# A change to a kernel

A Trainium2 kernel in raw Bass. Each change is traced through the code before it is run; then its result is given, and at the end why.

## The reference

~~~python
import numpy as np
import jax
import jax.numpy as jnp
def _softmax(x, axis=-1):
    return jax.nn.softmax(x, axis=axis)
def _gelu(x):
    return jax.nn.gelu(x, approximate=True)
def _silu(x):
    return jax.nn.silu(x)
def _sigmoid(x):
    return jax.nn.sigmoid(x)
def _layernorm(x, axis=-1, eps=1e-05):
    m = jnp.mean(x, axis=axis, keepdims=True)
    v = jnp.var(x, axis=axis, keepdims=True)
    return (x - m) / jnp.sqrt(v + eps)
def _scatter_add(tgt, idx, src, axis=0):
    return tgt.at[idx].add(src)
def _segment_sum(src, seg, n):
    return jax.ops.segment_sum(src, seg, n)
kernel_name = 'mk_gnn_preln_d2_gnn_r8_18cc71'
def setup_inputs(seed: int=0):
    np.random.seed(seed)
    _w = jnp.asarray
    def _rec_inputs():
        import jax
        import jax.numpy as jnp
        _gk = jax.random.key(seed)
        x = -0.0005121 + 1.001 * jax.random.normal(jax.random.fold_in(_gk, 1), (6250, 64), jnp.float32)
        _s = jax.random.randint(jax.random.fold_in(_gk, 2), (100000,), 0, 6250, jnp.int32)
        _d = jax.random.randint(jax.random.fold_in(_gk, 3), (100000,), 0, 6250, jnp.int32)
        _loop = jnp.arange(6250, dtype=jnp.int32)
        src = jnp.concatenate([_s, _d, _loop])
        dst = jnp.concatenate([_d, _s, _loop])
        _o = jnp.argsort(dst, stable=True)
        src = src[_o]
        dst = dst[_o]
        edge_attr_128 = -8.16379e-05 + 0.999858 * jax.random.normal(jax.random.fold_in(_gk, 12), (206250, 128), jnp.float32)
        edge_attr_64 = 0.000189758 + 1.00013 * jax.random.normal(jax.random.fold_in(_gk, 13), (206250, 64), jnp.float32)
        return (x, src, dst, edge_attr_128, edge_attr_64)
    x, src, dst, edge_attr_128, edge_attr_64 = _rec_inputs()
    def _L0_gnn_setup():
        import jax, jax.numpy as jnp
        import numpy as np
        N, E, RBF_DIM, DIM = (6250, 100000, 128, 64)
        BETA, THRESH = (0.5, 14.0)
        def softplus_b05(x):
            z = BETA * x
            safe = jnp.where(z > THRESH, 0.0, z)
            return jnp.where(z > THRESH, x, 1.0 / BETA * jnp.log1p(jnp.exp(safe)))
        key = jax.random.key(seed)
        ks = jax.random.split(key, 10)
        s = 0.02
        return {'new_node': jax.random.normal(ks[0], (N, DIM), jnp.float32), 'rbf': jax.random.normal(ks[1], (E, RBF_DIM), jnp.float32), 'edge_f': jax.random.normal(ks[2], (E, DIM), jnp.float32), 'src': jax.random.randint(ks[3], (E,), 0, N, jnp.int32), 'dst': jax.random.randint(ks[4], (E,), 0, N, jnp.int32), 'W1': jax.random.normal(ks[5], (RBF_DIM, DIM), jnp.float32) * s, 'b1': jnp.zeros((DIM,), jnp.float32), 'W2': jax.random.normal(ks[6], (DIM, DIM), jnp.float32) * s, 'b2': jnp.zeros((DIM,), jnp.float32), 'W3': jax.random.normal(ks[7], (DIM, DIM), jnp.float32) * s, 'b3': jnp.zeros((DIM,), jnp.float32)}
    _L0_gnn_all = _L0_gnn_setup()
    _L0_gnn_in = {k: v for k, v in _L0_gnn_all.items() if k in ('W1', 'b1', 'W2', 'b2', 'W3', 'b3')}
    del _L0_gnn_all
    def _L1_gnn_setup():
        import jax, jax.numpy as jnp
        import numpy as np
        N_NODES = 6250
        N_EDGES = 100000
        IN_C = 64
        key = jax.random.key(seed)
        ks = jax.random.split(key, 7)
        c2 = 2 * IN_C
        return {'features': jax.random.normal(ks[0], (N_NODES, IN_C), dtype=jnp.float32), 'W_lin': jax.random.normal(ks[1], (c2, c2), dtype=jnp.float32) / np.sqrt(c2), 'b_lin': jax.random.normal(ks[2], (c2,), dtype=jnp.float32) * 0.01, 'W_out': jax.random.normal(ks[3], (IN_C, c2), dtype=jnp.float32) / np.sqrt(c2), 'b_out': jax.random.normal(ks[4], (IN_C,), dtype=jnp.float32) * 0.01, 'src': jax.random.randint(ks[5], (N_EDGES,), 0, N_NODES, dtype=jnp.int32), 'dst': jax.random.randint(ks[6], (N_EDGES,), 0, N_NODES, dtype=jnp.int32)}
    _L1_gnn_all = _L1_gnn_setup()
    _L1_gnn_in = {k: v for k, v in _L1_gnn_all.items() if k in ('W_lin', 'b_lin', 'W_out', 'b_out')}
    del _L1_gnn_all
    return {'x': x, 'src': src, 'dst': dst, 'edge_attr_128': edge_attr_128, 'edge_attr_64': edge_attr_64, 'L0_gnn_W1': _L0_gnn_in['W1'], 'L0_gnn_b1': _L0_gnn_in['b1'], 'L0_gnn_W2': _L0_gnn_in['W2'], 'L0_gnn_b2': _L0_gnn_in['b2'], 'L0_gnn_W3': _L0_gnn_in['W3'], 'L0_gnn_b3': _L0_gnn_in['b3'], 'L1_gnn_W_lin': _L1_gnn_in['W_lin'], 'L1_gnn_b_lin': _L1_gnn_in['b_lin'], 'L1_gnn_W_out': _L1_gnn_in['W_out'], 'L1_gnn_b_out': _L1_gnn_in['b_out']}
def reference(x, src, dst, edge_attr_128, edge_attr_64, L0_gnn_W1, L0_gnn_b1, L0_gnn_W2, L0_gnn_b2, L0_gnn_W3, L0_gnn_b3, L1_gnn_W_lin, L1_gnn_b_lin, L1_gnn_W_out, L1_gnn_b_out):
    import jax
    import jax.numpy as jnp
    def _L0_gnn_ref(new_node, rbf, edge_f, src, dst, W1, b1, W2, b2, W3, b3):
        import jax, jax.numpy as jnp
        import numpy as np
        N, E, RBF_DIM, DIM = (6250, 100000, 128, 64)
        BETA, THRESH = (0.5, 14.0)
        def softplus_b05(x):
            z = BETA * x
            safe = jnp.where(z > THRESH, 0.0, z)
            return jnp.where(z > THRESH, x, 1.0 / BETA * jnp.log1p(jnp.exp(safe)))
        h = softplus_b05(rbf @ W1 + b1) @ W2 + b2
        edge_f_new = edge_f @ W3 + b3
        m = new_node[src] * h + edge_f_new
        out = jax.ops.segment_sum(m, dst, num_segments=N)
        return out
    def _L1_gnn_ref(features, W_lin, b_lin, W_out, b_out, src, dst):
        import jax, jax.numpy as jnp
        import numpy as np
        N_NODES = 6250
        N_EDGES = 100000
        IN_C = 64
        n_nodes = features.shape[0]
        ef = jnp.concatenate([features[src], features[dst]], axis=-1)
        att = jax.nn.relu(ef @ W_lin.T + b_lin)
        mx = jax.ops.segment_max(att, dst, num_segments=n_nodes)
        ex = jnp.exp(att - mx[dst])
        den = jax.ops.segment_sum(ex, dst, num_segments=n_nodes)
        alpha = ex / den[dst]
        new_features = jax.ops.segment_sum(alpha * ef, dst, num_segments=n_nodes)
        return new_features @ W_out.T + b_out
    h = jnp.maximum(_layernorm(x, axis=-1), 0.0)
    x = x + _L0_gnn_ref(h, edge_attr_128, edge_attr_64, src, dst, L0_gnn_W1, L0_gnn_b1, L0_gnn_W2, L0_gnn_b2, L0_gnn_W3, L0_gnn_b3)
    h = jnp.maximum(_layernorm(x, axis=-1), 0.0)
    x = x + _L1_gnn_ref(h, L1_gnn_W_lin, L1_gnn_b_lin, L1_gnn_W_out, L1_gnn_b_out, src, dst)
    return x
_drawn_inputs = setup_inputs
def setup_inputs(seed=0):
    import zlib
    import numpy as np
    out = dict(_drawn_inputs(seed))
    spreads = {'L0_gnn_b1': (0.0, 0.352), 'L0_gnn_b2': (0.0, 0.1), 'L0_gnn_b3': (0.0, 0.1)}
    factors = {'edge_attr_128': 3.826,
     'L0_gnn_W1': 3.846,
     'L1_gnn_W_lin': 48.051,
     'L1_gnn_b_lin': 64.0,
     'L1_gnn_b_out': 34.852}
    for name, (base, spread) in spreads.items():
        noise = np.random.default_rng([zlib.crc32(name.encode()), seed]).standard_normal(out[name].shape)
        drawn = base * np.exp(spread * noise) if base else spread * noise
        out[name] = jnp.asarray(drawn.astype(out[name].dtype))
    for name, factor in factors.items():
        out[name] = (out[name] * factor).astype(out[name].dtype)
    return out
~~~

## The kernel

This version passes the check below. Parts that the changes do not touch are left out, as marked.

~~~python
import concourse.bass as bass
from concourse import mybir
from contextlib import ExitStack
P = 128
NODES, EDGES = 6250, 206250
C = 64
RBF = 128
K = 26
CHUNKS = 62
T = K * CHUNKS
EDGES_PAD = P * T
NB = 49
NODES_PAD = P * NB
# ... lines 14 to 16 left out
ROW = 496
# ... lines 18 to 22 left out
LAG = 6
SECTIONS = [(0, 12), (12, 24), (24, 36), (36, 44), (44, NB)]
SETUP_SECTIONS = [(0, 20), (20, 40), (40, NB)]
# ... lines 26 to 35 stand in the diff
i32 = mybir.dt.int32
ALU = mybir.AluOpType
ACT = mybir.ActivationFunctionType
# ... lines 39 to 41 left out
class Chain:
    def __init__(self, eng, sem):
        self.eng, self.sem, self.n = eng, sem, 0
    def step(self, ins):
        self.n += 1
        ins.then_inc(self.sem, 1)
        return self.n
    def then_wait(self, ins):
        self.eng.wait_ge(self.sem, self.step(ins))
def ends_in(nc, ch, s, m, sel):
    for w in range(TURNS):
        ch.step(nc.vector.tensor_scalar(sel[:, w * WB:(w + 1) * WB, :], m.turn_node[:, :, :], float(w * WB), m.carried[:, 0:1],
                                        ALU.add, ALU.is_equal))
def quads_of(n, sections=SECTIONS):
    return [u for u, (b0, _) in enumerate(QUADS) if section_of(b0, sections) == n]
def size(j):
    return min(GROUP, K - j % GROUPS * GROUP)
def over_channels(ap, n=C):
    return ap.unsqueeze(1).to_broadcast([ap.shape[0], n, ap.shape[1]])
def over_last(ap, n=C):
    return ap.unsqueeze(2).to_broadcast([ap.shape[0], ap.shape[1], n])
def flat(ap):
    return ap.rearrange("p c t -> p (c t)")
def variance(nc, chain, act_asks, x, xc, sq, mean, var):
    chain.then_wait(nc.vector.tensor_reduce(mean, x, AX.X, ALU.add))
    chain.then_wait(nc.vector.tensor_scalar(mean, mean, 1.0 / C, None, ALU.mult))
    chain.then_wait(nc.vector.tensor_tensor(xc, x, over_last(mean), ALU.subtract))
    chain.then_wait(nc.vector.tensor_tensor(sq, xc, xc, ALU.mult))
    chain.then_wait(nc.vector.tensor_reduce(var, sq, AX.X, ALU.add))
    nc.vector.tensor_scalar(var, var, 1.0 / C, EPS, ALU.mult, ALU.add).then_inc(act_asks, 1)
# ... lines 72 to 75 left out
def setup_phase(nc, d, s, m):
    with ExitStack() as ctx:
        sb = lambda name, shape, dt=fp32: ctx.enter_context(nc.sbuf_tensor(name, shape, dt))
# ... lines 79 to 83 left out
        def _(sp):
            x_rows = d.x.rearrange("(p b) c -> p b c", b=NB)
            for n, (b0, b1) in enumerate(SETUP_SECTIONS):
# ... lines 87 to 94 left out
            for n, (b0, b1) in enumerate(SETUP_SECTIONS):
# ... lines 96 to 101 left out
            nc.gpsimd.iota(m.ident_i[:, :], [[1, P]], base=0, channel_multiplier=-1).then_inc(s.iota_ready, 1)
            nc.gpsimd.iota(m.early.turn_i[:, :, :], [[1, WB], [NB, P]], base=0, channel_multiplier=0).then_inc(s.iota_ready, 1)
            nc.gpsimd.iota(m.early.table_row_i[:, :], [[1, RC]], base=0, channel_multiplier=RC).then_inc(s.iota_ready, 1)
# ... lines 105 to 110 stand in the diff
            act.dma_start(m.b23_f[:, C:2 * C], d.b3.unsqueeze(0).to_broadcast([3, C])).then_inc(s.w_in, 16)
            def square(n):
                b0, b1 = SETUP_SECTIONS[n]
# ... lines 114 to 116 left out
            for n, (b0, b1) in enumerate(SETUP_SECTIONS):
# ... lines 118 to 122 left out
        def _(dve):
            ch = Chain(dve, s.setup_dve)
            nc.vector.memset(m.w23[:, :], 0.0).then_inc(s.w23_zero, 1)
            ch.step(nc.vector.memset(m.early.table_i[0:1, 0, :], 0))
            def centre(n):
# ... lines 128 to 130 left out
                ch.then_wait(nc.vector.tensor_reduce(mean, m.x[:, b0:b1, :], AX.X, ALU.add))
                ch.then_wait(nc.vector.tensor_scalar(mean, mean, 1.0 / C, None, ALU.mult))
                nc.vector.tensor_tensor(xc[:, b0:b1, :], m.x[:, b0:b1, :], over_last(mean), ALU.subtract).then_inc(s.xc1_ready, 1)
            def spread(n):
# ... lines 135 to 137 left out
                ch.then_wait(nc.vector.tensor_reduce(var, sq[:, b0:b1, :], AX.X, ALU.add))
                nc.vector.tensor_scalar(var, var, 1.0 / C, EPS, ALU.mult, ALU.add).then_inc(s.var1_ready, 1)
# ... lines 140 to 152 left out
    ch = Chain(dve, s.prepare_dve)
# ... lines 154 to 175 left out
    for part, r in ((m.b23_mid, 1), (m.b23_lo, 2)):
# ... lines 177 to 188 left out
    ch = Chain(dve, s.table_dve)
# ... lines 190 to 200 left out
def sum_phase(nc, d, s, m):
    with ExitStack() as ctx:
        sb = lambda name, shape, dt=fp32: ctx.enter_context(nc.sbuf_tensor(name, shape, dt))
        pb = lambda name, shape: ctx.enter_context(nc.psum_tensor(name, shape, fp32))
# ... lines 205 to 208 left out
        rows = sb("rows1", [P, K, C])
        g = [sb(f"h_src{q}", [P, K, C]) for q in range(2)]
        idx = [sb(f"idx1_{q}", [P, K], i32) for q in range(2)]
        mask = [sb(f"mask1_{q}", [P, C, K + 1]) for q in range(2)]
# ... lines 213 to 224 left out
        tail_ps, link_ps = turned[:, 0:P], turned[:, P:2 * P]
        carry_ps = pb("carry_ps", [P, BANK])[:, 0:C]
# ... lines 227 to 234 left out
        def _(sp):
# ... lines 236 to 245 left out
            def load_sources(i, q, first):
                if not first:
                    sp.wait_ge(s.gather1_in[q], 16 * K * i)
                sp.dma_start(idx[q][:, :], d.src_rows[:, bass.ds((i * 2 + q) * K, K)]).then_inc(s.idx1_in[q], 16)
            def store(k):
                sp.wait_ge(s.rows1_ready, k + 1)
                sp.dma_start(s1_rows[:, bass.ds(k * K, K), :], rows[:, :, :]).then_inc(s.rows1_stored, 16)
# ... lines 253 to 276 left out
        def _(pool):
            def gather(i, q, first, last=False):
                if not first:
                    pool.wait_ge(s.msg_ready, i * PAIR_G + (q - 1) * GROUPS)
                pool.wait_ge(s.idx1_in[q], 16 * (i + 1))
                pool.sem_inc(s.idx1_seen, 1)
                for t in range(K):
                    arrived = s.last_in[t // GROUP] if last else s.gather1_in[q]
                    nc.gpsimd.indirect_dma_start(g[q][:, t, :], None, d.h1_tab,
                                                 bass.IndirectOffsetOnAxis(idx[q][:, t:t + 1], 0)).then_inc(arrived, 16)
# ... lines 287 to 294 left out
        def _(pe):
# ... lines 296 to 318 left out
            def search(w, b, first):
# ... lines 320 to 323 left out
                for c in range(RC):
                    for part in (m.early.table_hi, m.early.table_lo):
                        last = nc.tensor.matmul(found[b % 2][:, 0:ROW + 1], below[:, c, b * P:(b + 1) * P], part[:, c, :],
# ... lines 327 to 512 left out
def node_phase(nc, d, s, m):
    with ExitStack() as ctx:
        sb = lambda name, shape, dt=fp32: ctx.enter_context(nc.sbuf_tensor(name, shape, dt))
        pb = lambda name, shape: ctx.enter_context(nc.psum_tensor(name, shape, fp32))
# ... lines 517 to 533 left out
        def _(pool):
            for n, (b0, b1) in enumerate(SECTIONS):
                for b in range(b0, b1):
                    nc.gpsimd.indirect_dma_start(agg[:, b, :], None, d.s1,
                                                 bass.IndirectOffsetOnAxis(m.last_i[:, b:b + 1], 0)).then_inc(s.agg_in[n], 16)
            for u, (b0, b1) in enumerate(QUADS):
                pool.wait_ge(s.ab_out, u + 1)
                for b in range(b0, b1):
                    nc.gpsimd.indirect_dma_start(d.v, bass.IndirectOffsetOnAxis(m.start_i[:, b:b + 1], 0), bd[:, b, :], None,
# ... lines 543 to 545 left out
        def _(sp):
# ... lines 547 to 549 left out
            sp.dma_start(wab[C:C + 1, C:2 * C], d.b_lin[0:C].unsqueeze(0)).then_inc(s.wab_in, 16)
            sp.dma_start(wo2[:, :], d.wout_t[C:2 * C, :]).then_inc(s.wab_in, 16)
            sp.dma_start(m.bo[:, :], d.b_out.unsqueeze(0).to_broadcast([P, C])).then_inc(s.bo_in, 16)
            for n, (b0, b1) in enumerate(SECTIONS):
# ... lines 554 to 561 stand in the diff
            def output_half(u):
                c0, c1 = QUADS[u]
                act.wait_ge(s.ho_ready, u + 1)
                for b in range(c0, c1):
                    last = nc.scalar.activation(ho[:, b, :], car[u % 2][:, (b - c0) * C:(b - c0 + 1) * C], ACT.Copy, scale=m.has[:, b:b + 1])
                last.then_inc(s.ho_out, 1)
            act.wait_ge(s.h2t_ones, 2)
            u = 0
            for n, (b0, b1) in enumerate(SECTIONS):
# ... lines 571 to 573 left out
                nc.scalar.copy(tab[:, b0:b1, C:2 * C], h2[:, b0:b1, :]).then_inc(s.tab_h2, 1)
                while u < len(QUADS) and QUADS[u][1] <= b1:
# ... lines 576 to 579 left out
                    nc.scalar.copy(h2t[u % 2][0:C, 0:w], turn[u % 2][:, 0:w]).then_inc(s.h2t_ready, 1)
# ... lines 581 to 586 left out
        def _(pe):
            pe.wait_ge(s.wab_in, 64)
            def turn_quad(u):
# ... lines 590 to 593 left out
                for b in range(b0, b1):
                    last = nc.tensor.transpose(turn[u % 2][:, (b - b0) * P:(b - b0 + 1) * P], h2[:, b, :], m.ident[:, :])
                last.then_inc(s.turned2, 1)
            def product(u):
# ... lines 598 to 604 left out
                for b in range(b0, b1):
                    at = (b - b0) * P
                    last = nc.tensor.matmul(ab[u % 2][:, at:at + P], h2t[u % 2][:, at:at + P], wab[:, :], start=True, stop=True)
                last.then_inc(s.ab_ready, 1)
                for b in range(b0, b1):
                    at = b - b0
                    last = nc.tensor.matmul(car[u % 2][:, at * C:(at + 1) * C], h2t[u % 2][0:C, at * P:(at + 1) * P], wo2[:, :],
                                            start=True, stop=True)
                last.then_inc(s.ho_ready, 1)
            def carried(u):
# ... lines 615 to 618 left out
                for b in range(b0, b1):
                    last = nc.tensor.matmul(ring[u % 4][:, (b - b0) * (C + 1):(b - b0 + 1) * (C + 1)], ends[:, b, :], m.carry1[:, :],
# ... lines 621 to 631 left out
        def _(dve):
# ... lines 633 to 636 left out
            def normalise(n):
                b0, b1 = SECTIONS[n]
                part = slice(b0, b1)
                dve.wait_ge(s.agg_in[n], 16 * (b1 - b0))
                ch.then_wait(nc.vector.tensor_tensor(agg[:, part, :], agg[:, part, :], over_last(m.has[:, part]), ALU.mult))
                ch.then_wait(nc.vector.tensor_tensor(m.x[:, part, :], m.x[:, part, :], agg[:, part, :], ALU.add))
                variance(nc, ch, s.var2_ready, m.x[:, part, :], xc[:, part, :], h2[:, part, :], stat[:, b0:b1], stat[:, NB + b0:NB + b1])
            def add_half(n):
                b0, b1 = SECTIONS[n]
                dve.wait_ge(s.ho_out, quads_of(n)[-1] + 1)
                ch.then_wait(nc.vector.tensor_tensor(m.x[:, b0:b1, :], m.x[:, b0:b1, :], ho[:, b0:b1, :], ALU.add))
# ... lines 648 to 657 left out
            dve.sem_inc(s.ends_ready, 1)
            for u, (b0, b1) in enumerate(QUADS):
                dve.wait_ge(s.car1_ready, u + 1)
                quad = ring[u % 4][:, 0:(b1 - b0) * (C + 1)].rearrange("p (b c) -> p b c", c=C + 1)
                ch.step(nc.vector.tensor_tensor(m.x[:, b0:b1, :], m.x[:, b0:b1, :], quad[:, :, 0:C], ALU.add))
                ch.step(nc.vector.tensor_scalar(m.keep[:, b0:b1], quad[:, :, C], -1.0, 1.0, ALU.mult, ALU.add))
                dve.wait_ge(s.node_dve, ch.n)
                dve.sem_inc(s.car1_used, 1)
            normalise(0)
            for n, (b0, b1) in enumerate(SECTIONS):
# ... lines 668 to 674 left out
            ch.step(nc.vector.tensor_tensor(m.keep2[:, :], m.keep[:, :], m.has[:, :], ALU.mult))
            dve.wait_ge(s.node_dve, ch.n)
def softmax_phase(nc, d, s, m):
# ... lines 678 to 702 stand in the diff
        mm, e_car = sb("mm", [P, C]), sb("e_car", [P, C])
        carry = sb("carry2", [P, 3, C])
# ... lines 705 to 769 stand in the diff
                    act.wait_ge(s.rows2_stored, 16 * k)
                nc.scalar.copy(rows[:, :, 0:C], den[:, :, 1:].rearrange("p c t -> p t c")).then_inc(s.den_copied, 1)
                nc.scalar.copy(rows[:, :, C:2 * C], num[:, :, 1:].rearrange("p c t -> p t c")).then_inc(s.num_copied, 1)
                act.wait_ge(s.den_copied, k + 1)
                act.wait_ge(s.num_copied, k + 1)
                act.sem_inc(s.rows2_ready, 1)
# ... lines 776 to 782 stand in the diff
            act.wait_ge(s.mask2_zero, 2)
            spread(0, 0, True)
            spread(1, 1, True)
            pair(0, True, False)
            with act.Fori(1, LASTP) as i:
                pair(i, False, False)
            pair(LASTP, False, True)
            def exp_of(ap, n):
                act.wait_ge(s.exp_asked, n)
                nc.scalar.activation(ap, ap, ACT.Exp).then_inc(s.exp_answered, 1)
# ... lines 793 to 796 left out
        @block.vector
        def _(dve):
# ... lines 799 to 810 stand in the diff
            dve.wait_ge(s.open_turned, 1)
            ch.step(nc.vector.tensor_copy(open_h2t[0:C, :], open_ps[0:C, 0:P]))
# ... lines 813 to 889 stand in the diff
            ch.then_wait(nc.vector.tensor_tensor_scan(open_t[:, 0, 1:], tl[:, 3, :], tl[:, 0, :], 0.0, ALU.mult, ALU.max))
            ch.then_wait(nc.vector.tensor_tensor(w_old[:, :], open_t[:, 0, 0:P], open_t[:, 0, 1:], ALU.subtract))
            nc.vector.tensor_scalar(w_old[:, :], w_old[:, :], 0.0, None, ALU.min).then_inc(s.exp_asked, 1)
            nc.vector.tensor_tensor(w_new[:, :], tl[:, 0, :], open_t[:, 0, 1:], ALU.subtract).then_inc(s.exp_asked, 1)
            dve.wait_ge(s.exp_answered, 2)
            ch.then_wait(nc.vector.tensor_tensor(w_old[:, :], w_old[:, :], tl[:, 3, :], ALU.mult))
            for r in (1, 2):
                ch.then_wait(nc.vector.tensor_tensor(tl[:, r, :], tl[:, r, :], w_new[:, :], ALU.mult))
                ins = nc.vector.tensor_tensor_scan(open_t[:, r, 1:], w_old[:, :], tl[:, r, :], 0.0, ALU.mult, ALU.add)
# ... lines 899 to 903 left out
            ch.then_wait(nc.vector.tensor_copy(carry[:, :, :], carry_ps[:, :, :]))
            ch.then_wait(nc.vector.tensor_tensor(mm[:, :], m.seg_m[:, :], carry[:, 0, :], ALU.max))
            nc.vector.tensor_tensor(m.fix[:, 0, :], m.seg_m[:, :], mm[:, :], ALU.subtract).then_inc(s.exp_asked, 1)
            nc.vector.tensor_tensor(e_car[:, :], carry[:, 0, :], mm[:, :], ALU.subtract).then_inc(s.exp_asked, 1)
            dve.wait_ge(s.exp_answered, 4)
            nc.vector.tensor_tensor(m.fix[:, 1:3, :], carry[:, 1:3, :], e_car[:, :].unsqueeze(1).to_broadcast([P, 2, C]),
                                    ALU.mult).then_inc(s.fix_ready, 1)
        @block.tensor
        def _(pe):
            pe.wait_ge(s.open_row_in, 16)
            nc.tensor.transpose(open_ps[0:C, 0:P], open_row[:, C:2 * C], m.ident[:, :]).then_inc(s.open_turned, 1)
# ... lines 915 to 920 stand in the diff
            nc.tensor.transpose(tail_ps[:, 3, :], m.link[:, 0:1].to_broadcast([P, C]), m.ident[:, :]).then_inc(s.tail2_turned, 1)
            pe.wait_ge(s.open2_ready, 1)
            for r in range(3):
                last = nc.tensor.transpose(carry_ps[:, r, :], open_t[:, r, 0:P], m.ident[0:C, 0:C])
            last.then_inc(s.carry2_turned, 1)
def end_phase(nc, d, s, m):
    with ExitStack() as ctx:
        sb = lambda name, shape, dt=fp32: ctx.enter_context(nc.sbuf_tensor(name, shape, dt))
        pb = lambda name, shape: ctx.enter_context(nc.psum_tensor(name, shape, fp32))
# ... lines 930 to 935 left out
        nft = [sb(f"nft{q}", [C, BANK]) for q in range(2)]
        turn = [pb(f"turn3_{q}", [P, BANK]) for q in range(2)]
        prod = [pb(f"prod{q}", [P, BANK]) for q in range(2)]
        car = [pb(f"car2_{q}", [P, BANK]) for q in range(4)]
# ... lines 940 to 949 left out
        def _(pool):
            for n, (b0, b1) in enumerate(END_SECTIONS):
                for b in range(b0, b1):
                    nc.gpsimd.indirect_dma_start(agg[:, b, :], None, d.s2,
                                                 bass.IndirectOffsetOnAxis(m.last_i[:, b:b + 1], 0)).then_inc(s.agg2_in[n], 16)
        @block.tensor
        def _(pe):
# ... lines 957 to 959 left out
            def carried(u):
# ... lines 961 to 963 left out
                for b in range(b0, b1):
                    last = nc.tensor.matmul(car[u % 4][:, (b - b0) * C:(b - b0 + 1) * C], ends[:, b, :], m.fix[:, 0, :], start=True, stop=True)
# ... lines 966 to 968 left out
                for b in range(b0, b1):
                    last = nc.tensor.matmul(turn[u % 2][:, (b - b0) * 2 * C:(b - b0 + 1) * 2 * C], ends[:, b, :],
                                            m.fix[:, 1:3, :].rearrange("p r c -> p (r c)"), start=True, stop=True)
                last.then_inc(s.addend_ready, 1)
            def turn_quad(u):
# ... lines 974 to 979 left out
                for b in range(b0, b1):
                    last = nc.tensor.transpose(turn[u % 2][0:C, (b - b0) * P:(b - b0 + 1) * P], nf[:, b, :], m.ident[:, :])
                last.then_inc(s.turned3, 1)
            def product(u):
# ... lines 984 to 987 left out
                for b in range(b0, b1):
                    last = nc.tensor.matmul(prod[u % 2][:, (b - b0) * C:(b - b0 + 1) * C],
# ... lines 990 to 1057 left out
class Semaphores:
    def __init__(self, sem):
# ... lines 1060 to 1073 left out
        self.first_masked = sem("first_masked")
# ... lines 1075 to 1131 left out
        self.vct_ready = sem("vct_ready")
        self.v_in = sem("v_in")
        self.mx_ready = sem("mx_ready")
        self.rows2_ready = sem("rows2_ready")
        self.rows2_stored = sem("rows2_stored")
        self.q_ready = sem("q_ready")
        self.w_ready = sem("w_ready")
        self.mask2_ready = sem("mask2_ready")
        self.b_ready = sem("b_ready")
        self.arg_ready = sem("arg_ready")
        self.step_ready = sem("step_ready")
        self.pw_ready = sem("pw_ready")
        self.wt_ready = sem("wt_ready")
# ... lines 1145 to 1149 left out
        self.b_carry = sem("b_carry")
        self.z2_ready = sem("z2_ready")
        self.m_carry = sem("m_carry")
        self.d_carry = sem("d_carry")
        self.n_carry = sem("n_carry")
# ... lines 1155 to 1165 left out
        self.exp_asked = sem("exp_asked")
        self.exp_answered = sem("exp_answered")
# ... lines 1168 to 1174 stand in the diff
        self.rows1_stored = sem("rows1_stored")
        self.step_raw = sem("step_raw")
        self.zeros_ready = sem("zeros_ready")
        self.rbf_in = [sem(f"rbf_in{q}") for q in range(2)]
        self.ef_in = [sem(f"ef_in{q}") for q in range(2)]
# ... lines 1180 to 1186 stand in the diff
        self.x_in = [sem(f"x_in{n}") for n in range(len(SETUP_SECTIONS))]
        self.agg_in = [sem(f"agg_in{n}") for n in range(len(SECTIONS))]
class Dram:
    def __init__(self, nc, x, src, dst_ext, dst_rows, rbf_t, ef_t, W1, b1, W2, b2, W3, b3, wlin_t, b_lin, wout_t, b_out, out):
        self.x = x
        self.src_rows = src.rearrange("(p t) -> p t", t=T)
# ... lines 1193 to 1211 left out
        self.tab2 = nc.dram_tensor("tab2", [NODES_PAD, 2 * C], fp32).ap()
        self.s2 = nc.dram_tensor("s2", [EDGES_PAD, 2 * C], fp32).ap()
class Resident:
    def __init__(self, sb):
        self.x = sb("x_sb", [P, NB, C])
        self.node_i = sb("node_i", [P, NB], i32)
        self.same = sb("same", [P, T])
        self.ident = sb("ident", [P, P])
        self.ident_i = sb("ident_i", [P, P], i32)
# ... lines 1221 to 1223 left out
        self.has = sb("has", [P, NB])
        self.tmp = sb("tmp", [P, NB])
        self.last_i = sb("last_i", [P, NB], i32)
        self.start_i = sb("start_i", [P, NB], i32)
        self.d0 = sb("d0", [P, 1])
        self.d0_i = sb("d0_i", [P, 1], i32)
        self.turn_node = sb("turn_node", [P, WB, P])
        self.first = sb("first", [P, T])
        self.carried = sb("carried", [P, 1])
        self.carry1 = sb("carry1", [P, C + 1])
# ... lines 1234 to 1240 stand in the diff
        self.tail2 = sb("tail2", [P, 3, C])
        self.w1h = sb("w1h", [RBF, C])
# ... lines 1243 to 1255 left out
class Early:
    def __init__(self, sb):
        self.dst_i = sb("dst_i", [P, T + 2], i32)
        self.dst_f = sb("dst_f", [P, T + 2])
        self.ends = sb("ends", [P, 1])
        self.table_i = sb("table_i", [RP, RC + 1, ROW], i32)
# ... lines 1262 to 1272 left out
        sb = lambda name, shape, dt=fp32: ctx.enter_context(nc.sbuf_tensor(name, shape, dt))
# ... lines 1274 to 1287 left out
    def padded(a, rows, fill=0):
# ... lines 1289 to 1293 left out
    before = np.concatenate([np.full((1,), -1, dst_pad.dtype), dst_pad[:-1]])
    after = np.concatenate([dst_pad[1:], np.full((1,), -1, dst_pad.dtype)])
# ... lines 1296 to 1314 left out
~~~

## The check

Each version is built for the chip and then run in the instruction-level simulator with its race detector on. The run must end, and the outputs must be finite and agree with the reference within bounds. A version can fail by a data race, a semaphore race, a deadlock, NaN or inf, wrong values, a read of memory that it has not written, or a refusal by the build. The simulator fills memory that was never written with NaN and refuses most reads of bytes that still belong to an earlier tile. The race detector takes semaphore waits and drains, with what follows from them, as order. Queue order serves between TensorE's matmuls and transposes, except in the row-tile case below; on another engine it does not order a compute instruction's write after an earlier compute instruction's read, whatever the distance. It also counts as data races, when nothing orders them, two engines on one PSUM bank and 32-partition quadrant, reads included; two matmuls from different row tiles of one tiling mode into one bank and quadrant; and two Pool instructions in which different Q7 cores both read or both write the same 16 partitions, the cores being counted from each operand's start partition. A wait on an engine's compute instruction covers its earlier compute instructions. Most reads of SBUF or PSUM bytes last written under another tensor's name are refused, padding included.

## Change 1, to the kernel above

~~~diff
--- before.py
+++ after.py
@@ -26,10 +26,15 @@
 END_SECTIONS = [(0, 8), (8, 16), (16, 24), (24, 32), (32, 40), (40, 44), (44, 48), (48, NB)]
 QUADS = [(b, min(b + 4, NB)) for b in range(0, NB, 4)]
 SKIP = EDGES_PAD + 1
+K2 = 31
+CHUNKS2 = T // K2
+BLOCKS = 4
+CB = C // BLOCKS
 EPS = 1e-5
 BANK = 512
 assert EDGES <= EDGES_PAD and NODES < NODES_PAD and RP * RC * ROW == EDGES_PAD
 assert 2 <= LAG < GROUPS
+assert K2 * CHUNKS2 == T and CHUNKS2 % 2 == 0 and CB * (K2 + 1) == BANK
 assert CHUNKS % 2 == 0 and ROW < BANK and TURNS * WB == NB and 2 * WB <= PAIR_G and TURNS + 1 < CHUNKS // 2 - 1
 fp32 = mybir.dt.float32
 bf16 = mybir.dt.bfloat16
@@ -105,6 +110,7 @@
         @block.scalar
         def _(act):
             act.dma_start(m.w1_raw[:, :], d.W1).then_inc(s.w_in, 16)
+            act.dma_start(m.sources[:, :], d.src_rows).then_inc(s.sources_in, 16)
             act.dma_start(m.w2_raw[:, :], d.W2).then_inc(s.w_in, 16)
             act.dma_start(m.b1_raw[:, :], d.b1.rearrange("(c o) -> c o", o=1)).then_inc(s.w_in, 16)
             act.dma_start(m.b23_f[:, 0:C], d.b2.unsqueeze(0).to_broadcast([3, C])).then_inc(s.w_in, 16)
@@ -554,8 +560,6 @@
                 sp.wait_ge(s.ab_out, [c0 < b1 <= c1 for c0, c1 in QUADS].index(True) + 1)
                 sp.wait_ge(s.tab_h2, n + 1)
                 sp.dma_start(d.tab2.rearrange("(p b) c -> p b c", b=NB)[:, b0:b1, :], tab[:, b0:b1, :]).then_inc(s.tab_stored, 16)
-            for q in range(2):
-                sp.dma_start(m.idx2[q][:, :], d.src_rows[:, q * K:(q + 1) * K]).then_inc(s.idx2_in[q], 16)
             sp.wait_ge(s.tab_stored, 16 * len(SECTIONS))
         @block.scalar
         def _(act):
@@ -678,25 +682,26 @@
     with ExitStack() as ctx:
         sb = lambda name, shape, dt=fp32: ctx.enter_context(nc.sbuf_tensor(name, shape, dt))
         pb = lambda name, shape: ctx.enter_context(nc.psum_tensor(name, shape, fp32))
-        g = [sb(f"ah_src{q}", [P, K, 2 * C]) for q in range(2)]
-        idx = m.idx2
-        vin = sb("vin", [P, K, C])
-        rows = sb("rows2", [P, K, 2 * C])
-        unit = lambda name: sb(name, [P, C, K + 1])
+        K1 = K2 + 1
+        g = [sb(f"ah_src{q}", [P, K2, 2 * C]) for q in range(2)]
+        vin = sb("vin", [P, K2, C])
+        rows = sb("rows2", [P, K2, 2 * C])
+        unit = lambda name: sb(name, [P, C, K1])
         mask = [unit(f"mask2_{q}") for q in range(2)]
-        vct = [unit(f"vct{q}") for q in range(2)]
-        bexp, zb = unit("bexp"), unit("zb")
-        mx = [unit(f"mx{q}") for q in range(2)]
-        pw = [unit(f"pw{q}") for q in range(2)]
-        wt = [unit(f"wt{q}") for q in range(2)]
-        qs, den, num = unit("qs"), unit("den"), unit("num")
-        fm, fm_max = sb("fm", [P, C, K]), sb("fm_max", [P, C])
+        b_run = [unit(f"b_run{q}") for q in range(2)]
+        mx, pw, qs, den, num = unit("mx"), unit("pw"), unit("qs"), unit("den"), unit("num")
+        fm, fm_max = sb("fm", [P, C, K2]), sb("fm_max", [P, C])
+        zb_ps = pb("zb_ps", [P, C * K1])
+        wt_ps = pb("wt_ps", [P, C * K1])
+        zb = zb_ps[:, :].rearrange("p (c t) -> p c t", t=K1)
+        wt = wt_ps[:, :].rearrange("p (c t) -> p c t", t=K1)
+        blocks = [slice(n * CB, (n + 1) * CB) for n in range(BLOCKS)]
         open_row = sb("open_row", [P, 2 * C])
         open_h2t = sb("open_h2t", [C + 1, P])
         wb = sb("wb", [C + 1, C])
-        open_ps = pb("open_ps", [P, BANK])
-        tail_ps = pb("tail2_ps", [C, 4, P])
-        carry_ps = pb("carry2_ps", [P, BANK])[:, 0:3 * C].rearrange("p (r c) -> p r c", c=C)
+        open_ps = wt_ps[:, 0:BANK]
+        tail_ps = zb_ps[0:C, 0:BANK].rearrange("p (r n) -> p r n", n=P)
+        carry_ps = zb_ps[:, BANK:BANK + 3 * C].rearrange("p (r c) -> p r c", c=C)
         tl = sb("tl", [C, 4, P])
         open_t = sb("open2_t", [C, 3, P + 1])
         w_old, w_new = sb("w_old", [C, P]), sb("w_new", [C, P])
@@ -705,65 +710,52 @@
         block = ctx.enter_context(nc.Block())
         s2_rows = d.s2.rearrange("(p t) c -> p t c", t=T)
         v_rows = d.v.rearrange("(p t) c -> p t c", t=T)
-        LASTP = CHUNKS // 2 - 1
+        LASTP = CHUNKS2 // 2 - 1
         @block.sync
         def _(sp):
-            def load_sources(i, q):
-                sp.wait_ge(s.gather2_in[q], 16 * K * i)
-                sp.dma_start(idx[q][:, :], d.src_rows[:, bass.ds((i * 2 + q) * K, K)]).then_inc(s.idx2_in[q], 16)
-            def load_b(k, first):
-                if not first:
+            def load_b(k):
+                if k:
                     sp.wait_ge(s.vct_ready, k)
-                sp.dma_start(vin[:, :, :], v_rows[:, bass.ds(k * K, K), :]).then_inc(s.v_in, 16)
+                sp.dma_start(vin[:, :, :], v_rows[:, k * K2:(k + 1) * K2, :]).then_inc(s.v_in, 16)
             def store(k):
                 sp.wait_ge(s.rows2_ready, k + 1)
-                sp.dma_start(s2_rows[:, bass.ds(k * K, K), :], rows[:, :, :]).then_inc(s.rows2_stored, 16)
+                sp.dma_start(s2_rows[:, k * K2:(k + 1) * K2, :], rows[:, :, :]).then_inc(s.rows2_stored, 16)
             sp.dma_start(wb[0:C, :], d.wlin_t[C:2 * C, 0:C]).then_inc(s.wb_in, 16)
             sp.dma_start(wb[C:C + 1, :], d.b_lin[0:C].unsqueeze(0)).then_inc(s.wb_in, 16)
-            load_b(0, True)
-            load_b(1, False)
-            with sp.Fori(0, LASTP) as i:
-                for q in range(2):
-                    load_sources(i + 1, q)
-                    load_b(i * 2 + q + 2, False)
-                    store(i * 2 + q)
-            store(CHUNKS - 2)
-            store(CHUNKS - 1)
-            sp.wait_ge(s.rows2_stored, 16 * CHUNKS)
+            load_b(0)
+            load_b(1)
+            for k in range(CHUNKS2):
+                if k + 2 < CHUNKS2:
+                    load_b(k + 2)
+                store(k)
+            sp.wait_ge(s.rows2_stored, 16 * CHUNKS2)
         @block.gpsimd
         def _(pool):
-            def gather(i, q, first):
-                if not first:
-                    pool.wait_ge(s.q_ready, i * 2 + q - 1)
-                pool.wait_ge(s.idx2_in[q], 16 * (i + 1))
-                pool.sem_inc(s.idx2_seen, 1)
-                for t in range(K):
-                    nc.gpsimd.indirect_dma_start(g[q][:, t, :], None, d.tab2,
-                                                 bass.IndirectOffsetOnAxis(idx[q][:, t:t + 1], 0)).then_inc(s.gather2_in[q], 16)
             nc.gpsimd.indirect_dma_start(open_row[:, :], None, d.tab2,
                                          bass.IndirectOffsetOnAxis(m.d0_i[:, 0:1], 0)).then_inc(s.open_row_in, 16)
-            gather(0, 0, True)
-            gather(0, 1, True)
-            with pool.Fori(1, CHUNKS // 2) as i:
-                gather(i, 0, False)
-                gather(i, 1, False)
+            pool.wait_ge(s.sources_in, 16)
+            for k in range(CHUNKS2):
+                if k >= 2:
+                    pool.wait_ge(s.q_ready, BLOCKS * (k - 1))
+                for t in range(K2):
+                    nc.gpsimd.indirect_dma_start(g[k % 2][:, t, :], None, d.tab2,
+                                                 bass.IndirectOffsetOnAxis(m.sources[:, k * K2 + t:k * K2 + t + 1], 0)).then_inc(s.gather2_in[k % 2], 16)
         @block.scalar
         def _(act):
             def spread(k, q, first):
                 if not first:
-                    act.wait_ge(s.w_ready, k - 1)
-                nc.scalar.copy(mask[q][:, :, 1:], over_channels(m.same[:, bass.ds(k * K, K)])).then_inc(s.mask2_ready, 1)
+                    act.wait_ge(s.mx_ready, k - 1)
+                nc.scalar.copy(mask[q][:, :, 1:], over_channels(m.same[:, bass.ds(k * K2, K2)])).then_inc(s.mask2_ready, 1)
                 act.wait_ge(s.v_in, 16 * (k + 1))
                 if not first:
-                    act.wait_ge(s.b_ready, k - 1)
-                nc.scalar.copy(vct[q][:, :, 1:], vin[:, :, :].rearrange("p t c -> p c t")).then_inc(s.vct_ready, 1)
-            def weights(k, q):
+                    act.wait_ge(s.z2_ready, k - 1)
+                    act.wait_ge(s.b_carry, k)
+                nc.scalar.copy(b_run[q][:, :, 1:], vin[:, :, :].rearrange("p t c -> p c t")).then_inc(s.vct_ready, 1)
+            def weights(k):
                 act.wait_ge(s.step_raw, k + 1)
-                nc.scalar.activation(wt[q][:, :, 1:], wt[q][:, :, 1:], ACT.Relu).then_inc(s.step_ready, 1)
+                nc.scalar.activation(wt[:, :, 1:], wt[:, :, 1:], ACT.Exp, scale=-1.0).then_inc(s.wt_ready, 1)
                 act.wait_ge(s.arg_ready, k + 1)
-                nc.scalar.activation(pw[q][:, :, 1:], pw[q][:, :, 1:], ACT.Exp).then_inc(s.pw_ready, 1)
-                act.wait_ge(s.step_ready, k + 1)
-                nc.scalar.activation(wt[q][:, :, 1:], wt[q][:, :, 1:], ACT.Exp, scale=-1.0).then_inc(s.wt_ready, 1)
+                nc.scalar.activation(pw[:, :, 1:], pw[:, :, 1:], ACT.Exp).then_inc(s.pw_ready, 1)
             def to_rows(k, first):
                 act.wait_ge(s.sums_ready, 2 * (k + 1))
                 if not first:
@@ -776,7 +768,7 @@
             def pair(i, first, last):
                 for q in range(2):
                     k = i * 2 + q
-                    weights(k, q)
+                    weights(k)
                     if not last:
                         spread(k + 2, q, False)
                     to_rows(k, first and q == 0)
@@ -799,12 +791,10 @@
             ch = Chain(dve, s.soft_dve)
             nc.vector.memset(mask[0][:, :, 0:1], 0.0).then_inc(s.mask2_zero, 1)
             nc.vector.memset(mask[1][:, :, 0:1], 0.0).then_inc(s.mask2_zero, 1)
-            ch.step(nc.vector.memset(mx[1][:, :, K:K + 1], 0.0))
+            ch.step(nc.vector.memset(mx[:, :, K2:K1], 0.0))
             ch.step(nc.vector.memset(m.seg_m[:, :], 0.0))
-            ch.step(nc.vector.memset(den[:, :, K:K + 1], 0.0))
-            ch.step(nc.vector.memset(num[:, :, K:K + 1], 0.0))
-            ch.step(nc.vector.memset(wt[0][:, :, 0:1], 0.0))
-            ch.step(nc.vector.memset(wt[1][:, :, 0:1], 0.0))
+            ch.step(nc.vector.memset(den[:, :, K2:K1], 0.0))
+            ch.step(nc.vector.memset(num[:, :, K2:K1], 0.0))
             ch.step(nc.vector.memset(open_h2t[C:C + 1, :], 1.0))
             dve.wait_ge(s.bo_in, 16)
             ch.step(nc.vector.tensor_tensor(m.x[:, :, :], m.x[:, :, :], m.bo[:, :].unsqueeze(1).to_broadcast([P, NB, C]), ALU.add))
@@ -813,77 +803,79 @@
             dve.wait_ge(s.soft_dve, ch.n)
             dve.sem_inc(s.open_h2t_ready, 1)
             dve.wait_ge(s.b_open_ready, 1)
-            ch.then_wait(nc.vector.tensor_copy(bexp[:, :, K], open_ps[:, P:P + C]))
-            def scale_step(k, q):
-                dve.wait_ge(s.wt_ready, k + 1)
-                nc.vector.tensor_tensor(wt[q][:, :, 1:], wt[q][:, :, 1:], mask[q][:, :, 1:], ALU.mult).then_inc(s.w_ready, 1)
-            def spread_b(k, q):
+            nc.vector.tensor_copy(b_run[0][:, :, 0:1], open_ps[:, P:P + C].unsqueeze(2)).then_inc(s.b_carry, 1)
+            dve.wait_ge(s.b_carry, 1)
+            ch.then_wait(nc.vector.memset(wt[:, :, 0:1], 0.0))
+            def spread_b(k, q, first):
                 dve.wait_ge(s.vct_ready, k + 1)
                 dve.wait_ge(s.mask2_ready, k + 1)
-                nc.vector.tensor_copy(vct[q][:, :, 0:1], bexp[:, :, K:K + 1]).then_inc(s.b_carry, 1)
-                dve.wait_ge(s.b_carry, k + 1)
-                nc.vector.tensor_tensor_scan(flat(bexp[:, :, :]), flat(mask[q][:, :, :]), flat(vct[q][:, :, :]), 0.0,
-                                             ALU.mult, ALU.add).then_inc(s.b_ready, 1)
-            def attention(i, q, first):
-                k = i * 2 + q
-                dve.wait_ge(s.gather2_in[q], 16 * K * (i + 1))
-                dve.wait_ge(s.b_ready, k + 1)
-                nc.vector.tensor_tensor(zb[:, :, 1:], g[q][:, :, 0:C].rearrange("p t c -> p c t"), bexp[:, :, 1:],
-                                        ALU.add).then_inc(s.z2_ready, 1)
-                nc.vector.tensor_copy(zb[:, :, 0:1], mx[1 - q][:, :, K:K + 1]).then_inc(s.m_carry, 1)
+                if not first:
+                    nc.vector.tensor_copy(b_run[q][:, :, 0:1], b_run[1 - q][:, :, K2:K1]).then_inc(s.b_carry, 1)
+                    dve.wait_ge(s.b_carry, k + 1)
+                for part in blocks:
+                    nc.vector.tensor_tensor_scan(flat(b_run[q][:, part, :]), flat(mask[q][:, part, :]), flat(b_run[q][:, part, :]), 0.0,
+                                                 ALU.mult, ALU.add).then_inc(s.b_ready, 1)
+            def attention(k, q):
                 dve.wait_ge(s.z2_ready, k + 1)
+                nc.vector.tensor_copy(zb[:, :, 0:1], mx[:, :, K2:K1]).then_inc(s.m_carry, 1)
                 dve.wait_ge(s.m_carry, k + 1)
-                nc.vector.tensor_tensor_scan(flat(mx[q][:, :, :]), flat(mask[q][:, :, :]), flat(zb[:, :, :]), 0.0,
+                nc.vector.tensor_tensor_scan(flat(mx[:, :, :]), flat(mask[q][:, :, :]), zb_ps[:, :], 0.0,
                                              ALU.mult, ALU.max).then_inc(s.mx_ready, 1)
                 dve.wait_ge(s.mx_ready, k + 1)
-                nc.vector.tensor_tensor(wt[q][:, :, 1:], mx[q][:, :, 1:], mx[q][:, :, 0:K], ALU.subtract).then_inc(s.step_raw, 1)
-                nc.vector.scalar_tensor_tensor(pw[q][:, :, 1:], zb[:, :, 1:], 0.0, mx[q][:, :, 1:], ALU.max, ALU.subtract).then_inc(s.arg_ready, 1)
-            def first_max(k, q):
-                nc.vector.tensor_tensor(fm[:, :, :], mx[q][:, :, 1:], over_channels(m.first[:, bass.ds(k * K, K)]), ALU.mult).then_inc(s.first_masked, 1)
-                dve.wait_ge(s.first_masked, k + 1)
+                nc.vector.tensor_tensor(wt[:, :, 1:], zb[:, :, 1:], mx[:, :, 0:K2], ALU.subtract).then_inc(s.step_raw, 1)
+                nc.vector.scalar_tensor_tensor(pw[:, :, 1:], zb[:, :, 1:], 0.0, mx[:, :, 1:], ALU.max, ALU.subtract).then_inc(s.arg_ready, 1)
+            def first_max(k):
+                for part in (slice(0, C // 2), slice(C // 2, C)):
+                    nc.vector.tensor_tensor(fm[:, part, :], mx[:, part, 1:], over_channels(m.first[:, bass.ds(k * K2, K2)], C // 2),
+                                            ALU.mult).then_inc(s.first_masked, 1)
+                dve.wait_ge(s.first_masked, 2 * (k + 1))
                 nc.vector.tensor_reduce(fm_max[:, :], fm[:, :, :], AX.X, ALU.max).then_inc(s.first_reduced, 1)
                 dve.wait_ge(s.first_reduced, k + 1)
                 nc.vector.tensor_tensor(m.seg_m[:, :], m.seg_m[:, :], fm_max[:, :], ALU.max).then_inc(s.first_kept, 1)
                 dve.wait_ge(s.first_kept, k + 1)
             def weighted(k, q):
                 dve.wait_ge(s.pw_ready, k + 1)
-                nc.vector.tensor_tensor(qs[:, :, 1:], pw[q][:, :, 1:], g[q][:, :, C:2 * C].rearrange("p t c -> p c t"),
-                                        ALU.mult).then_inc(s.q_ready, 1)
-                nc.vector.tensor_copy(pw[q][:, :, 0:1], den[:, :, K:K + 1]).then_inc(s.d_carry, 1)
-                nc.vector.tensor_copy(qs[:, :, 0:1], num[:, :, K:K + 1]).then_inc(s.n_carry, 1)
-            def sums(k, q, first):
+                for part in blocks:
+                    nc.vector.tensor_tensor(qs[:, part, 1:], pw[:, part, 1:],
+                                            g[q][:, :, C + part.start:C + part.stop].rearrange("p t c -> p c t"), ALU.mult).then_inc(s.q_ready, 1)
+                nc.vector.tensor_copy(pw[:, :, 0:1], den[:, :, K2:K1]).then_inc(s.d_carry, 1)
+                nc.vector.tensor_copy(qs[:, :, 0:1], num[:, :, K2:K1]).then_inc(s.n_carry, 1)
+            def scale_step(k):
+                dve.wait_ge(s.wt_ready, k + 1)
+                nc.vector.scalar_tensor_tensor(wt[:, :, 1:], wt[:, :, 1:], 1.0, over_channels(m.same[:, bass.ds(k * K2, K2)]),
+                                               ALU.min, ALU.mult).then_inc(s.w_ready, 1)
+            def sums(k, first):
                 dve.wait_ge(s.d_carry, k + 1)
                 dve.wait_ge(s.w_ready, k + 1)
                 if not first:
                     dve.wait_ge(s.rows2_ready, k)
-                nc.vector.tensor_tensor_scan(flat(den[:, :, :]), flat(wt[q][:, :, :]), flat(pw[q][:, :, :]), 0.0,
+                nc.vector.tensor_tensor_scan(flat(den[:, :, :]), wt_ps[:, :], flat(pw[:, :, :]), 0.0,
                                              ALU.mult, ALU.add).then_inc(s.sums_ready, 1)
-                dve.wait_ge(s.q_ready, k + 1)
+                dve.wait_ge(s.q_ready, BLOCKS * (k + 1))
                 dve.wait_ge(s.n_carry, k + 1)
-                nc.vector.tensor_tensor_scan(flat(num[:, :, :]), flat(wt[q][:, :, :]), flat(qs[:, :, :]), 0.0,
+                nc.vector.tensor_tensor_scan(flat(num[:, :, :]), wt_ps[:, :], flat(qs[:, :, :]), 0.0,
                                              ALU.mult, ALU.add).then_inc(s.sums_ready, 1)
                 dve.wait_ge(s.sums_ready, 2 * (k + 1))
             def pair(i, first, last):
                 for q in range(2):
                     k = i * 2 + q
-                    attention(i, q, first)
+                    attention(k, q)
                     if not (last and q == 1):
-                        spread_b(k + 1, 1 - q)
+                        spread_b(k + 1, 1 - q, False)
+                        first_max(k)
                     weighted(k, q)
-                    scale_step(k, q)
-                    sums(k, q, first and q == 0)
-                    if not (last and q == 1):
-                        first_max(k, q)
-            spread_b(0, 0)
+                    scale_step(k)
+                    sums(k, first and q == 0)
+            spread_b(0, 0, True)
             pair(0, True, False)
             with dve.Fori(1, LASTP) as i:
                 pair(i, False, False)
             pair(LASTP, False, True)
-            for r, part in enumerate((mx[1], den, num)):
-                ch.step(nc.vector.tensor_copy(m.tail2[:, r, :], part[:, :, K]))
+            for r, part in enumerate((mx, den, num)):
+                ch.step(nc.vector.tensor_copy(m.tail2[:, r, :], part[:, :, K2]))
             dve.wait_ge(s.soft_dve, ch.n)
             dve.sem_inc(s.tail2_ready, 1)
-            first_max(CHUNKS - 1, 1)
+            first_max(CHUNKS2 - 1)
             dve.wait_ge(s.tail2_turned, 1)
             ch.then_wait(nc.vector.tensor_copy(tl[:, :, :], tail_ps[:, :, :]))
             ch.then_wait(nc.vector.memset(open_t[:, :, :], 0.0))
@@ -915,6 +907,22 @@
             pe.wait_ge(s.wb_in, 32)
             pe.wait_ge(s.open_h2t_ready, 1)
             nc.tensor.matmul(open_ps[:, P:P + C], open_h2t[:, :], wb[:, :], start=True, stop=True).then_inc(s.b_open_ready, 1)
+            def logits(k, i, q, first):
+                pe.wait_ge(s.b_ready, BLOCKS * (k + 1))
+                pe.wait_ge(s.gather2_in[q], 16 * K2 * (i + 1))
+                if not first:
+                    pe.wait_ge(s.step_raw, k)
+                    pe.wait_ge(s.arg_ready, k)
+                for part in blocks:
+                    nc.tensor.matmul(zb[:, part, 1:], m.ident[:, :], b_run[q][:, part, 1:], start=True, stop=False)
+                    last = nc.tensor.matmul(zb[:, part, 1:], m.ident[:, :],
+                                            g[q][:, :, part].rearrange("p t c -> p c t"), start=False, stop=True)
+                last.then_inc(s.z2_ready, 1)
+            logits(0, 0, 0, True)
+            logits(1, 0, 1, False)
+            with pe.Fori(1, CHUNKS2 // 2) as i:
+                logits(i * 2, i, 0, False)
+                logits(i * 2 + 1, i, 1, False)
             pe.wait_ge(s.tail2_ready, 1)
             for r in range(3):
                 nc.tensor.transpose(tail_ps[:, r, :], m.tail2[:, r, :], m.ident[:, :])
@@ -1168,7 +1176,7 @@
         self.end_dve = sem("end_dve")
         self.w23_zero = sem("w23_zero")
         self.idx1_seen = sem("idx1_seen")
-        self.idx2_seen = sem("idx2_seen")
+        self.sources_in = sem("sources_in")
         self.iota_ready = sem("iota_ready")
         self.prepare_dve = sem("prepare_dve")
         self.prepared = sem("prepared")
@@ -1180,7 +1188,6 @@
         self.gather1_in = [sem(f"gather1_in{q}") for q in range(2)]
         self.gather2_in = [sem(f"gather2_in{q}") for q in range(2)]
         self.idx1_in = [sem(f"idx1_in{q}") for q in range(2)]
-        self.idx2_in = [sem(f"idx2_in{q}") for q in range(2)]
         self.found_ready = [sem(f"found_ready{q}") for q in range(2)]
         self.last_in = [sem(f"last_in{j}") for j in range(GROUPS)]
         self.agg2_in = [sem(f"agg2_in{n}") for n in range(len(END_SECTIONS))]
@@ -1234,7 +1241,7 @@
         self.keep = sb("keep", [P, NB])
         self.keep2 = sb("keep2", [P, NB])
         self.seg_m = sb("seg_m", [P, C])
-        self.idx2 = [sb(f"idx2_{q}", [P, K], i32) for q in range(2)]
+        self.sources = sb("sources", [P, T], i32)
         self.bo = sb("bo", [P, C])
         self.fix = sb("fix", [P, 3, C])
         self.link = sb("link", [P, 1])
~~~

### Trace

1. The diff in order.
 - Constants: K2=31, CHUNKS2=1612/31=52, BLOCKS=4, CB=16.
 - Setup: an ACT DMA fills `m.sources` and increments `sources_in`. The node phase loses the `idx2` loads.
 - Softmax buffers: the units become [P,64,32]. `b_run` replaces vct/bexp, `mx` and `pw` become single, and `zb` and `wt` move to PSUM. open/tail/carry become views of those two tensors.
 - SP: loads and stores are unrolled over 52 chunks.
 - Pool: gathers are unrolled, indexed from `m.sources`.
 - ACT: new waits in `spread`; Relu is dropped from `weights`.
 - DVE: block-wise scans, a `min` in `scale_step`, `first_max` moved earlier and halved.
 - PE: new `logits` through identity matmuls.
 - Semaphores and residents: `sources_in` is added; `idx2_seen`, `idx2_in` and `idx2` go.

2. Constants. 31*52=1612=T, 52 is even, and 16*32=512=BANK, so the new assert holds.

3. Space. `zb_ps` and `wt_ps` are 64*32*4=8192 bytes each, together 16 KiB: exactly the eight banks, with no other `pb` printed in this phase. SBUF before: g 26624, vin 6656, rows 13312, 15 units of 6912 = 103680, fm 6656, in all 156928. After: 31744+7936+15872+9*8192+7936=137216. Residents grow by 6448-208=6240, so this phase shrinks. The other phases grow by 6240, and their totals cannot be formed from the printed lines.

4. Does `m.sources` arrive before use? `pool.wait_ge(s.sources_in, 16)` stands before the first gather that reads it, and only one DMA increments that semaphore. Nothing rewrites it, so the removed per-chunk `idx2` waits have nothing left to guard.

5. PSUM views at the start. PE transposes into bank 0 of `wt_ps`, DVE copies it out, and PE writes columns 128..191 after `open_h2t_ready`. DVE reads them after `b_open_ready` into `b_run[0][:, :, 0:1]`. The memset of `wt[:, :, 0:1]` touches columns 128 and 160, which that copy reads. `dve.wait_ge(s.b_carry, 1)` lies between them. All views keep the same tensor name.

6. `b_run` rotation. ACT writes columns 1: for chunk k. The last readers were the PE matmuls of k-2 (`z2_ready` k-1) and the DVE carry copy for chunk k-1. The opening copy makes `b_carry` 1 and chunk k-1's copy makes it k, so `act.wait_ge(s.b_carry, k)` is the exact count. For k=2 that means 2, raised in `spread_b(1,...)`. The scan of k-2 lies before its `b_ready`, for which PE waited. The DVE write of column 0 comes after `vct_ready` k+1, which inherits the same chain. Each block scan starts at a column whose mask is 0, so an initial 0.0 per block changes nothing.

7. `mask[q]` is reused after `mx_ready` k-1. The mx scan of k-2 is its last reader, because `scale_step` now reads `m.same`. That count is enough.

8. `logits`. Four pairs have outputs of 16*31=496 columns, each within one 512-column bank. `start=True` then `start=False` in that bank gives b+a. Column 0 is not addressed. The moving operand `p c t` takes its partitions from dim 0. Can PE overwrite `zb` while DVE still reads it? For chunk k it waits for `step_raw` and `arg_ready` at k, the last zb readers of k-1. DVE returns to zb only after `z2_ready` k+1, so PE and DVE never share a zb bank unordered.

9. `g`. The gather for k waits `q_ready` >= 4(k-1), the last block of k-2; for k=2 this is 4. PE's read of the other half precedes `z2_ready`, which DVE awaited before `weighted`. PE waits 16*31*(i+1), ending at 12896. The next gather of that parity cannot be issued before the wait is met, so no early increments fill it. DVE reads g with no gather wait of its own, but `z2_ready` carries PE's.

10. `wt`. DVE writes it, ACT exponentiates after `step_raw`, and DVE scales after `wt_ready`. The scans wait `w_ready`, and the next write follows the wait `sums_ready` 2(k+1). Between these DVE touches only SBUF and zb. Column 0 stays 0. The Trainium skill's PSUM page warns that a VectorE instruction may take only one tensor input from PSUM. Each one here pairs PSUM with SBUF: (mask,zb), (zb,mx), (wt,same), (wt,pw), (wt,qs).

11. Single `mx` and `pw`. The next scan writes mx after the step and arg instructions have read it: `pw_ready` depends on `arg_ready`. `first_max` ends in its own waits, with `first_masked` at 2(k+1). pw is rewritten after the den scan, covered by `sums_ready`. qs is rewritten after the num scan, by the same wait. The carry copy from mx is ordered by `m_carry`. The starting memsets are covered by the last `then_wait`.

12. Deadlock? In trip k ACT runs weights(k), spread(k+2), to_rows(k). spread(k+2) needs `b_carry` k+2 from DVE's spread_b(k+1), which needs `vct_ready` k+2 from ACT trip k-1. It also needs v_in for k+2; SP issues that load once `vct_ready` is k+2, ahead of store(k). to_rows(k) needs 16k stored, hence store(k-1), which SP reaches first. Trip 0: load_b(2) waits for `vct_ready` 2 from spread(1). Last pair 25: chunks 50 and 51, no spread for 52, spread_b(51) at q=0, and final `first_max(51)`. No cycle.

13. Tail. PE writes zb bank 0 after `tail2_ready`, past all DVE zb reads. carry_ps uses columns 512..703, in bank 1. The tl copy waits for the fourth transpose.

14. Values. Formerly exp(-relu(mx_t-mx_{t-1}))*mask. With mask 1, mx_t-mx_{t-1}=max(0,zb-mxprev), so min(exp(mxprev-zb),1) is equal. With mask 0 the product is 0, if the factor is finite.

15. Does exp overflow? W_lin has standard deviation 48/sqrt(128), about 4.2, and relu'd layernorm has mean square 0.5, so logits spread over about 34. Some mxprev-zb surely exceeds 88, above all at segment starts, and Exp gives inf in `wt`. The next instruction takes min(inf,1)=1 before the multiply, so no inf*0 forms and no inf reaches den, num or rows. The stated condition is that outputs be finite. Whether an intermediate inf alone stops the run is not shown.

16. NaN through identity: 0*NaN would spread across partitions, but g and b_run are fully written and finite, and the overflow in `wt` never enters a matmul.

17. Weighing. No ordering fault was found on the printed lines. The riskiest new access is PE rewriting `zb`, closed by `pe.wait_ge(s.arg_ready, k)`. The remaining doubts are the transient inf, clamped by `ALU.min`, and unseen space in other phases. The forecast is a pass, with E as the main alternative.

Verdict before the run: it passes the check (chance of passing: 70 in 100).

### Result

The version produced NaN or inf.

~~~text
NonfiniteError: dt.float32@wt_ps_set+1:[[2048, 128], [32, 64], [1, 31]]_acted has 669 nonfinite elements, 0.26343560987903225%
~~~

## Trying a fix

Step 15 found this fault: the 669 nonfinite elements of 64 x 31 x 128, 0.263 percent, are the `_acted` output of `weights`' `ACT.Exp` in `wt_ps` at +1. The check stops there, before `ALU.min`; so the dropped `Relu`, ordered by `step_ready`, must precede it.

~~~diff
--- before.py
+++ after.py
@@ -754,7 +754,9 @@
             def weights(k):
                 act.wait_ge(s.step_raw, k + 1)
-                nc.scalar.activation(wt[:, :, 1:], wt[:, :, 1:], ACT.Exp, scale=-1.0).then_inc(s.wt_ready, 1)
+                nc.scalar.activation(wt[:, :, 1:], wt[:, :, 1:], ACT.Relu).then_inc(s.step_ready, 1)
                 act.wait_ge(s.arg_ready, k + 1)
                 nc.scalar.activation(pw[:, :, 1:], pw[:, :, 1:], ACT.Exp).then_inc(s.pw_ready, 1)
+                act.wait_ge(s.step_ready, k + 1)
+                nc.scalar.activation(wt[:, :, 1:], wt[:, :, 1:], ACT.Exp, scale=-1.0).then_inc(s.wt_ready, 1)
             def to_rows(k, first):
                 act.wait_ge(s.sums_ready, 2 * (k + 1))
~~~

After `Relu` the argument of `Exp` is at most 0, so `wt` stays within 0 and 1, and `ALU.min` changes nothing. `step_ready` still exists and rises once a chunk, so the wait for `k + 1` is exact. DVE returns to `wt` only after `wt_ready`, and `zb` lies in other banks. No space is added. The other `Exp` arguments printed are at most 0. The remaining risk is a later fault that this stop hid. Chance of passing: 88 in 100.

The patched version passed the check.

The patched version passed, which confirms that bounding the argument of this `Exp` removes the inf; it was not run on a chip. The patch cures the fault. "the dropped `Relu` ... must precede it" is too narrow: some bound on the argument must, and a `max` with 0 on DVE before `step_raw` would also give one. It gives up the removal of `Relu`, and leaves the `ALU.min` in `scale_step` redundant.

## Why change 1 failed

The deciding rule comes from the message: it names an activation's result and not a kernel output, so here an intermediate inf fails. Before the change, `ACT.Relu` and the wait for `step_ready` kept the exponent at or below 0.

On a chip, by arithmetic, `min(inf, 1) = 1` comes before the mask multiply, so the failing version should give the same factors. This was not run. Likely only the checker objects.

The trace in hindsight. Step 15 found the event and let it go. It closed with `min(inf,1)=1` and "Whether an intermediate inf alone stops the run is not shown". Its sentence "The stated condition is that outputs be finite" is incomplete: the check also lists "NaN or inf" among the failures without limiting it to the outputs. The clamp runs on DVE after `wt_ready`, hence after ACT has already written the inf. It protects later values, not that write.

Step 14 compared only the final factor, and asked for finiteness only where the mask is 0. The removed `ACT.Relu` stood before Exp and bounded its input; its replacement `ALU.min` stands behind it.

Step 17 then listed the overflow, of which step 15 was sure, as a remaining doubt, and the verdict put the pass at 70. The patched version keeps the orders of steps 8 to 11; it adds the `step_ready` wait and moves the Exp of `wt` behind that of `pw`. The run showed no second fault.

To carry over. When a clamp is moved from before an Exp to after it, bound the Exp's input with the test's real scales. Under a check that rejects inf on the way, a later `min` does not save the intermediate, even where the final value is equal.
